# Two-layer attention block with gated second layer, written as a raw five-engine program with software-pipelined head pairs

A Trainium2 kernel in raw Bass, reviewed for correctness before it was run.

## The reference

~~~python
import numpy as np
import jax
import jax.numpy as jnp
def _softmax(x, axis=-1):
    return jax.nn.softmax(x, axis=axis)
def _gelu(x):
    return jax.nn.gelu(x, approximate=True)
def _silu(x):
    return jax.nn.silu(x)
def _sigmoid(x):
    return jax.nn.sigmoid(x)
def _layernorm(x, axis=-1, eps=1e-05):
    m = jnp.mean(x, axis=axis, keepdims=True)
    v = jnp.var(x, axis=axis, keepdims=True)
    return (x - m) / jnp.sqrt(v + eps)
def _scatter_add(tgt, idx, src, axis=0):
    return tgt.at[idx].add(src)
def _segment_sum(src, seg, n):
    return jax.ops.segment_sum(src, seg, n)
kernel_name = 'mk_seq_preln_d1_jaxref_r8_be47e3'
def setup_inputs(seed: int=0):
    np.random.seed(seed)
    _w = jnp.asarray
    def _L0_attn_setup():
        import jax, jax.numpy as jnp
        import numpy as np
        INDIM = 128
        NHEADS = 16
        DK = INDIM // NHEADS
        DV = INDIM // NHEADS
        B, S = (4, 256)
        key = jax.random.key(seed)
        ks = jax.random.split(key, 5)
        x = jax.random.normal(ks[0], (B, S, INDIM), dtype=jnp.float32)
        std_qk = np.sqrt(2.0 / (INDIM + DK)).astype(np.float32)
        std_v = np.sqrt(2.0 / (INDIM + DV)).astype(np.float32)
        Wq = jax.random.normal(ks[1], (NHEADS * DK, INDIM), dtype=jnp.float32) * std_qk
        Wk = jax.random.normal(ks[2], (NHEADS * DK, INDIM), dtype=jnp.float32) * std_qk
        Wv = jax.random.normal(ks[3], (NHEADS * DV, INDIM), dtype=jnp.float32) * std_v
        std_o = np.sqrt(2.0 / (NHEADS * DV + INDIM)).astype(np.float32)
        Wo = jax.random.normal(ks[4], (INDIM, NHEADS * DV), dtype=jnp.float32) * std_o
        bq = jnp.zeros((NHEADS * DK,), jnp.float32)
        bk = jnp.zeros((NHEADS * DK,), jnp.float32)
        bv = jnp.zeros((NHEADS * DV,), jnp.float32)
        bo = jnp.zeros((INDIM,), jnp.float32)
        return {'x': x, 'Wq': Wq, 'bq': bq, 'Wk': Wk, 'bk': bk, 'Wv': Wv, 'bv': bv, 'Wo': Wo, 'bo': bo}
    _L0_attn_in = _L0_attn_setup()
    def _L0_ffn_setup():
        import jax, jax.numpy as jnp
        import numpy as np
        import math
        DIM = 128
        NUM_HEADS = 16
        SHARED_HEADS = 1
        ROUTED_HEADS = 3
        HEAD_DIM = DIM // NUM_HEADS
        B, N = (2, 256)
        key = jax.random.key(seed)
        ks = jax.random.split(key, 16)
        s = 1.0 / math.sqrt(DIM)
        inp = {'x': jax.random.normal(ks[0], (B, N, DIM), dtype=jnp.float32), 'Wq': jax.random.uniform(ks[1], (DIM, DIM), minval=-s, maxval=s), 'bq': jax.random.uniform(ks[2], (DIM,), minval=-s, maxval=s), 'Wk': jax.random.uniform(ks[3], (DIM, DIM), minval=-s, maxval=s), 'bk': jax.random.uniform(ks[4], (DIM,), minval=-s, maxval=s), 'Wv': jax.random.uniform(ks[5], (DIM, DIM), minval=-s, maxval=s), 'bv': jax.random.uniform(ks[6], (DIM,), minval=-s, maxval=s), 'Wp': jax.random.uniform(ks[7], (DIM, DIM), minval=-s, maxval=s), 'bp': jax.random.uniform(ks[8], (DIM,), minval=-s, maxval=s), 'Wr': jax.random.uniform(ks[9], (NUM_HEADS - SHARED_HEADS, DIM), minval=-s, maxval=s), 'br': jax.random.uniform(ks[10], (NUM_HEADS - SHARED_HEADS,), minval=-s, maxval=s), 'Ws': jax.random.uniform(ks[11], (2, DIM), minval=-s, maxval=s), 'bs': jax.random.uniform(ks[12], (2,), minval=-s, maxval=s), 'temperature': jnp.full((NUM_HEADS, 1, 1), float(np.log(np.expm1(1.0 / 0.24))), dtype=jnp.float32), 'query_embedding': 0.02 * jax.random.normal(ks[13], (NUM_HEADS, 1, HEAD_DIM), dtype=jnp.float32)}
        return inp
    _L0_ffn_in = _L0_ffn_setup()
    _d = {'L0_attn_x': _L0_attn_in['x'], 'L0_attn_Wq': _L0_attn_in['Wq'], 'L0_attn_bq': _L0_attn_in['bq'], 'L0_attn_Wk': _L0_attn_in['Wk'], 'L0_attn_bk': _L0_attn_in['bk'], 'L0_attn_Wv': _L0_attn_in['Wv'], 'L0_attn_bv': _L0_attn_in['bv'], 'L0_attn_Wo': _L0_attn_in['Wo'], 'L0_attn_bo': _L0_attn_in['bo'], 'L0_ffn_Wq': _L0_ffn_in['Wq'], 'L0_ffn_bq': _L0_ffn_in['bq'], 'L0_ffn_Wk': _L0_ffn_in['Wk'], 'L0_ffn_bk': _L0_ffn_in['bk'], 'L0_ffn_Wv': _L0_ffn_in['Wv'], 'L0_ffn_bv': _L0_ffn_in['bv'], 'L0_ffn_Wp': _L0_ffn_in['Wp'], 'L0_ffn_bp': _L0_ffn_in['bp'], 'L0_ffn_Wr': _L0_ffn_in['Wr'], 'L0_ffn_br': _L0_ffn_in['br'], 'L0_ffn_Ws': _L0_ffn_in['Ws'], 'L0_ffn_bs': _L0_ffn_in['bs'], 'L0_ffn_temperature': _L0_ffn_in['temperature'], 'L0_ffn_query_embedding': _L0_ffn_in['query_embedding']}
    _x0 = _d['L0_attn_x']
    _d['L0_attn_x'] = jax.random.normal(jax.random.fold_in(jax.random.key(seed), 1), (2, 1024, 128), dtype=_x0.dtype)
    del _x0
    return _d
def reference(L0_attn_x, L0_attn_Wq, L0_attn_bq, L0_attn_Wk, L0_attn_bk, L0_attn_Wv, L0_attn_bv, L0_attn_Wo, L0_attn_bo, L0_ffn_Wq, L0_ffn_bq, L0_ffn_Wk, L0_ffn_bk, L0_ffn_Wv, L0_ffn_bv, L0_ffn_Wp, L0_ffn_bp, L0_ffn_Wr, L0_ffn_br, L0_ffn_Ws, L0_ffn_bs, L0_ffn_temperature, L0_ffn_query_embedding):
    def _L0_attn_ref(x, Wq, bq, Wk, bk, Wv, bv, Wo, bo):
        import jax, jax.numpy as jnp
        import numpy as np
        INDIM = 128
        NHEADS = 16
        DK = INDIM // NHEADS
        DV = INDIM // NHEADS
        B, S = (4, 256)
        b, s, _ = x.shape
        q = (x @ Wq.T + bq).reshape(b, s, NHEADS, DK)
        k = (x @ Wk.T + bk).reshape(b, s, NHEADS, DK)
        v = (x @ Wv.T + bv).reshape(b, s, NHEADS, DV)
        w = jnp.einsum('bshd,bzhd->bhsz', q, k)
        w = w / jnp.sqrt(jnp.float32(DV))
        w = jax.nn.softmax(w, axis=-1)
        vw = jnp.einsum('bhsz,bzhd->bshd', w, v)
        vw = vw.reshape(b, s, NHEADS * DV)
        out = vw @ Wo.T + bo
        return out
    def _L0_ffn_ref(x, Wq, bq, Wk, bk, Wv, bv, Wp, bp, Wr, br, Ws, bs, temperature, query_embedding):
        import jax, jax.numpy as jnp
        import numpy as np
        import math
        DIM = 128
        NUM_HEADS = 16
        SHARED_HEADS = 1
        ROUTED_HEADS = 3
        HEAD_DIM = DIM // NUM_HEADS
        B, N = (2, 256)
        Bsz, Nn, C = x.shape
        H, hd = (NUM_HEADS, HEAD_DIM)
        def heads(W, b):
            y = x @ W.T + b
            return y.reshape(Bsz, Nn, H, hd).transpose(0, 2, 1, 3)
        q = heads(Wq, bq)
        k = heads(Wk, bk)
        v = heads(Wv, bv)
        q_norm = q / jnp.linalg.norm(q, axis=-1, keepdims=True)
        q_scaled = (q_norm + query_embedding[None]) * jax.nn.softplus(temperature)[None]
        attn = jnp.einsum('bhqd,bhkd->bhqk', q_scaled, k) / math.sqrt(hd)
        attn = jax.nn.softmax(attn, axis=-1)
        h = jnp.einsum('bhqk,bhkd->bhqd', attn, v)
        h = h.transpose(0, 2, 1, 3).reshape(Bsz, Nn, C)
        gates = jax.nn.softmax(h @ Wr.T + br, axis=-1)
        _, idx = jax.lax.top_k(gates, ROUTED_HEADS)
        mask = jax.nn.one_hot(idx, H - SHARED_HEADS, dtype=gates.dtype).sum(axis=-2)
        routed_gates = gates * mask * ROUTED_HEADS
        sw = jax.nn.softmax(h @ Ws.T + bs, axis=-1)
        shared_gates = sw * SHARED_HEADS
        weight_0 = sw * 2.0
        shared_gates = weight_0[..., 0:1] * shared_gates
        routed_gates = weight_0[..., 1:2] * routed_gates
        masked_gates = jnp.concatenate([shared_gates, routed_gates], axis=-1)
        out = h * masked_gates.sum(axis=-1, keepdims=True)
        return out @ Wp.T + bp
    x = L0_attn_x
    x = x + _L0_attn_ref(_layernorm(x, axis=-1), L0_attn_Wq, L0_attn_bq, L0_attn_Wk, L0_attn_bk, L0_attn_Wv, L0_attn_bv, L0_attn_Wo, L0_attn_bo)
    x = x + _L0_ffn_ref(_layernorm(x, axis=-1), L0_ffn_Wq, L0_ffn_bq, L0_ffn_Wk, L0_ffn_bk, L0_ffn_Wv, L0_ffn_bv, L0_ffn_Wp, L0_ffn_bp, L0_ffn_Wr, L0_ffn_br, L0_ffn_Ws, L0_ffn_bs, L0_ffn_temperature, L0_ffn_query_embedding)
    return x
_drawn_inputs = setup_inputs
def setup_inputs(seed=0):
    import zlib
    import numpy as np
    out = dict(_drawn_inputs(seed))
    spreads = {'L0_attn_bq': (0.0, 0.315),
     'L0_attn_bk': (0.0, 2.0),
     'L0_attn_bv': (0.0, 0.1),
     'L0_attn_bo': (0.0, 0.1),
     'L0_ffn_temperature': (4.151041507720947, 0.6)}
    factors = {'L0_ffn_bq': 8.0,
     'L0_ffn_bk': 64.0,
     'L0_ffn_Wr': 29.674,
     'L0_ffn_br': 42.551,
     'L0_ffn_Ws': 8.0,
     'L0_ffn_bs': 64.0,
     'L0_ffn_query_embedding': 8.0}
    for name, (base, spread) in spreads.items():
        noise = np.random.default_rng([zlib.crc32(name.encode()), seed]).standard_normal(out[name].shape)
        drawn = base * np.exp(spread * noise) if base else spread * noise
        out[name] = jnp.asarray(drawn.astype(out[name].dtype))
    for name, factor in factors.items():
        out[name] = (out[name] * factor).astype(out[name].dtype)
    return out
~~~

## The kernel

A first version; none has passed the check yet.

The kernel computes both pre-norm attention layers for both batches as four segments of eight head pairs, in one continuous pipeline over 32 pairs. Queries and keys are split into three bf16 parts, and six part products stacked along the contraction recover near-fp32 scores. A cheaper three-product pass finds each row's maximum one to two pairs ahead, and two extra contraction rows subtract it inside the score matmul. Projections, normalisation, output projection and gating are slotted between pairs and reuse the score banks, with hand-counted semaphores ordering everything.

~~~python
import concourse.bass as bass
from concourse import mybir
from contextlib import ExitStack
F32 = mybir.dt.float32
BF16 = mybir.dt.bfloat16
ALU = mybir.AluOpType
ACT = mybir.ActivationFunctionType
AX = mybir.AxisListType
B, S, D, H = 2, 1024, 128, 16
DH = D // H
TILES = S // 128
HALF = 512
PAIRS = H // 2
SEGMENTS = 2 * B
ALL_PAIRS = SEGMENTS * PAIRS
NG = H - 1
TOP = 3
EPS = 1e-5
Q_PART = [0, 0, 1, 0, 2, 1]
K_PART = [0, 1, 0, 2, 0, 1]
COMBOS = len(Q_PART)
CROWS = COMBOS * DH
SROWS = CROWS + 2
MROWS = 3 * DH
VROW = DH + 1
VPAIR = 2 * TILES * VROW
AHEAD = 3
W_COLS = {}
_at = 0
for _name, _n in (("q1", D), ("k1", D), ("v1", D), ("o1", D), ("q2", D), ("k2", D), ("v2", D),
                  ("p2", D + NG + 2), ("ident", D), ("same_head", D)):
    W_COLS[_name] = (_at, _at + _n)
    _at += _n
W_WIDTH = _at
COLS = ["bq1", "bk1", "bq2", "bk2", "qe", "temp"]
R_COLS = {}
_at = 0
for _name, _n in (("bv1", D), ("bo1", D), ("bv2", D), ("bp", D), ("brs", NG + 2)):
    R_COLS[_name] = (_at, _at + _n)
    _at += _n
R_WIDTH = _at
OUTW = D + NG + 2
def moe_attention_program(nc, x, wmat, wcol, wrow, out, qc, kc, os_):
    ctx = ExitStack()
    with ctx:
        def sb(name, shape, dt=F32):
            return ctx.enter_context(nc.sbuf_tensor(name, shape, dt))
        def sem(name):
            return ctx.enter_context(nc.semaphore(name))
        X = sb("X", [128, B, TILES, D])
        W = sb("W", [128, W_WIDTH])
        C = sb("C", [128, len(COLS)])
        R = sb("R", [128, R_WIDTH])
        col = {n: C[:, i:i + 1] for i, n in enumerate(COLS)}
        w = {n: W[:, a:b] for n, (a, b) in W_COLS.items()}
        row = {n: R[:, a:b] for n, (a, b) in R_COLS.items()}
        qbias = sb("qbias", [128, 1])
        head_scale = sb("head_scale", [128, 1])
        soft = sb("soft", [128, 3])
        stats = sb("stats", [128, TILES, 6])
        mv = sb("mv", [128, TILES, 2])
        var = sb("var", [128, TILES])
        lnv = sb("lnv", [128, TILES])
        rs0 = sb("rs0", [128, TILES])
        rst = sb("rst", [128, TILES])
        rstd = sb("rstd", [128, TILES])
        XN = sb("XN", [128, TILES, D])
        XNT = sb("XNT", [128, S])
        QT = sb("QT", [128, S])
        KT = sb("KT", [128, S])
        QR = sb("QR", [128, S])
        QB = sb("QB", [128, 3, S], BF16)
        KB = sb("KB", [128, 3, S], BF16)
        SQ = sb("SQ", [128, S])
        N2 = sb("N2", [128, S])
        LN2 = sb("LN2", [128, S])
        Y = sb("Y", [128, S])
        VA = sb("VA", [128, ALL_PAIRS, VPAIR])
        STQ = sb("STQ", [128, 2, S], BF16)
        STK = sb("STK", [128, 2, S], BF16)
        MXQ = sb("MXQ", [128, 2, S], BF16)
        MXK = sb("MXK", [128, 2, HALF], BF16)
        VR = sb("VR", [128, 2, VPAIR])
        NM = sb("NM", [128, 2, 2 * TILES])
        NB = sb("NB", [2 * TILES, 2, 2, 128], BF16)
        PT = sb("PT", [128, 2, 4, HALF])
        E = sb("E", [128, 2, HALF])
        ON = sb("ON", [128, S])
        DEN = sb("DEN", [128, S])
        RDEN = sb("RDEN", [128, S])
        ONN = sb("ONN", [128, S])
        Z = sb("Z", [128, TILES, OUTW])
        GL = sb("GL", [128, TILES, NG + 2])
        GE = sb("GE", [128, TILES, NG + 2])
        GM = sb("GM", [128, 2, TILES])
        T8 = sb("T8", [128, TILES, 8])
        GS = sb("GS", [128, 2, TILES])
        GR = sb("GR", [128, 2, TILES])
        G3 = sb("G3", [128, 3, TILES])
        SW = sb("SW", [128, TILES, 2])
        gate = sb("gate", [128, TILES])
        ST = ctx.enter_context(nc.psum_tensor("ST", [128, 2, HALF], F32))
        MX = ctx.enter_context(nc.psum_tensor("MX", [128, 2, 2 * HALF], F32))
        PV = ctx.enter_context(nc.psum_tensor("PV", [128, HALF], F32))
        XB = ctx.enter_context(nc.psum_tensor("XB", [128, HALF], F32))
        bank = [ST[:, 0, :], ST[:, 1, :], XB[:, :]]
        x_loaded = [sem(f"x_loaded{b}") for b in range(B)]
        w_loaded = sem("w_loaded")
        ones_ready = sem("ones_ready")
        small_act = sem("small_act")
        small_ready = sem("small_ready")
        ld_mx = [sem(f"ld_mx{u}") for u in range(2)]
        ld_st = [sem(f"ld_st{u}") for u in range(2)]
        ld_m = [sem(f"ld_m{u}") for u in range(2)]
        st_ready, exp_done = sem("st_ready"), sem("exp_done")
        mx_ready, mx_taken = sem("mx_ready"), sem("mx_taken")
        mt_ready, nm_first, nm_ready = sem("mt_ready"), sem("nm_first"), sem("nm_ready")
        pv_done, evac = sem("pv_done"), sem("evac")
        e_store = [sem(f"e_store{u}") for u in range(2)]
        ln_dve, var_ready, rs_act, xn_ready = sem("ln_dve"), sem("var_ready"), sem("rs_act"), sem("xn_ready")
        c_ready, c_act, c_dve = sem("c_ready"), sem("c_act"), sem("c_dve")
        sq_ready, n_ready, n_act = sem("sq_ready"), sem("n_ready"), sem("n_act")
        pool1, pool2 = sem("pool1"), sem("pool2")
        parts_stored = sem("parts_stored")
        on_loaded, e_dve, on_ready = sem("on_loaded"), sem("e_dve"), sem("on_ready")
        biased, e_done = sem("biased"), sem("e_done")
        y_ready, y_taken = sem("y_ready"), sem("y_taken")
        z_ready, z_taken = sem("z_ready"), sem("z_taken")
        g_dve, g_act, out_ready, out_stored = sem("g_dve"), sem("g_act"), sem("out_ready"), sem("out_stored")
        G_STEPS, G_BEFORE = 18, 5
        block = ctx.enter_context(nc.Block())
        def wait(eng, s, value):
            if not isinstance(value, int) or value > 0:
                eng.wait_ge(s, value)
        @block.sync
        def _(sp):
            for b in range(B):
                sp.dma_start(X[:, b], x[b * S:(b + 1) * S].rearrange("(t p) c -> p t c", p=128))\
                  .then_inc(x_loaded[b], 16)
                if b == 0:
                    sp.dma_start(W[:, :], wmat).then_inc(w_loaded, 16)
                    sp.dma_start(C[:, :], wcol).then_inc(w_loaded, 16)
                    sp.dma_start(R[:, :], wrow.to_broadcast([128, R_WIDTH])).then_inc(w_loaded, 16)
            def load_max(p, u):
                for g in range(4):
                    hh, kh = g // 2, g % 2
                    sp.dma_start(MXQ[32 * g:32 * g + MROWS, u, :],
                                 qc[bass.ds(2 * p + hh, 1), 0:MROWS, :]).then_inc(ld_mx[u], 16)
                    sp.dma_start(MXK[32 * g:32 * g + MROWS, u, :],
                                 kc[bass.ds(2 * p + hh, 1), 0:MROWS, kh * HALF:(kh + 1) * HALF])\
                      .then_inc(ld_mx[u], 16)
            def load_scores(p, u):
                for hh in range(2):
                    sp.dma_start(STQ[64 * hh:64 * hh + CROWS, u, :], qc[bass.ds(2 * p + hh, 1)])\
                      .then_inc(ld_st[u], 16)
                    sp.dma_start(STK[64 * hh:64 * hh + CROWS, u, :], kc[bass.ds(2 * p + hh, 1)])\
                      .then_inc(ld_st[u], 16)
                sp.dma_start(VR[:, u, :], VA[:, bass.ds(p, 1), :]).then_inc(ld_st[u], 16)
            def load_shift(u):
                for hh in range(2):
                    for part in range(2):
                        r = 64 * hh + CROWS + part
                        sp.dma_start(STQ[r:r + 1, u, :], NB[TILES * hh:TILES * (hh + 1), u, part, :])\
                          .then_inc(ld_m[u], 16)
            def store_result(p, u):
                for hh in range(2):
                    for qh in range(2):
                        g = 2 * hh + qh
                        sp.dma_start(os_[bass.ds(2 * p + hh, 1), qh], E[32 * g:32 * g + VROW, u, :])\
                          .then_inc(e_store[u], 16)
            def pair(p, u, first=False, left=3):
                if left >= 1:
                    if not first:
                        sp.wait_ge(pv_done, TILES * p)
                    load_scores(p + 1, 1 - u)
                if not first:
                    sp.wait_ge(evac, p)
                    store_result(p - 1, 1 - u)
                if left >= 3:
                    sp.wait_ge(mx_ready, 2 * TILES * (p + 2))
                    load_max(p + 3, 1 - u)
                if left >= 1:
                    sp.wait_ge(nm_ready, p + 2)
                    load_shift(1 - u)
            sp.wait_ge(parts_stored, 2 * COMBOS * 16)
            load_max(0, 0)
            load_max(1, 1)
            sp.wait_ge(ones_ready, 2)
            sp.wait_ge(c_dve, 5)
            load_scores(0, 0)
            sp.wait_ge(nm_ready, 1)
            load_shift(0)
            sp.wait_ge(mx_ready, 2 * TILES)
            load_max(2, 0)
            pair(0, 0, first=True)
            with sp.Fori(0, 2) as k:
                pair(2 * k + 1, 1)
                pair(2 * k + 2, 0)
            for g in range(SEGMENTS - 1):
                sp.wait_ge(parts_stored, 2 * COMBOS * 16 * g + 2 * 2 * COMBOS * 16)
                sp.wait_ge(c_dve, 5 * g + 10)
                with sp.Fori(4 * g + 2, 4 * g + 6) as k:
                    pair(2 * k + 1, 1)
                    pair(2 * k + 2, 0)
            for left in (2, 1, 0):
                p = ALL_PAIRS - 1 - left
                pair(p, p % 2, left=left)
            sp.wait_ge(evac, ALL_PAIRS)
            store_result(ALL_PAIRS - 1, 1)
            for b in range(B):
                sp.wait_ge(out_ready, b + 1)
                sp.dma_start(out[b * S:(b + 1) * S].rearrange("(t p) c -> p t c", p=128), X[:, b])\
                  .then_inc(out_stored, 16)
            sp.wait_ge(out_stored, 16 * B)
            sp.wait_ge(parts_stored, SEGMENTS * 2 * COMBOS * 16)
            for u in range(2):
                sp.wait_ge(e_store[u], ALL_PAIRS // 2 * 64)
        @block.tensor
        def _(pe):
            def maxima(pm, u, qt, loaded=None):
                if loaded is not None:
                    pe.wait_ge(ld_mx[u], loaded)
                for hh in range(2):
                    wait(pe, mx_taken, 2 * TILES * pm + 2 * qt + hh - 1)
                    for kh in range(2):
                        g = 2 * hh + kh
                        last = nc.tensor.matmul(MX[:, hh, kh * HALF:(kh + 1) * HALF],
                                                MXQ[32 * g:32 * g + MROWS, u, qt * 128:(qt + 1) * 128],
                                                MXK[32 * g:32 * g + MROWS, u, :], start=True, stop=True)
                    last.then_inc(mx_ready, 1)
            def turn_maxima(pm, u):
                pe.wait_ge(mx_taken, 2 * TILES * pm + 2 * TILES)
                wait(pe, nm_ready, pm)
                nc.tensor.transpose(XB[0:2 * TILES, 0:128], NM[:, u, :], w["ident"]).then_inc(mt_ready, 1)
            def scores(p, u, s, half):
                for hh in range(2):
                    j = 2 * half + hh
                    n = 4 * TILES * p + 4 * s + j
                    wait(pe, exp_done, n - 1)
                    r = slice(64 * hh, 64 * hh + SROWS)
                    nc.tensor.matmul(ST[:, j % 2, :], STK[r, u, s * 128:(s + 1) * 128],
                                     STQ[r, u, half * HALF:(half + 1) * HALF],
                                     start=True, stop=True).then_inc(st_ready, 1)
            def values(p, u, s):
                pe.wait_ge(exp_done, 4 * TILES * p + 4 * s + 4)
                if s == 0:
                    wait(pe, evac, p)
                for j in range(4):
                    half, hh = j // 2, j % 2
                    g = 2 * hh + half
                    v = (hh * TILES + s) * VROW
                    last = nc.tensor.matmul(PV[32 * g:32 * g + VROW, :], VR[:, u, v:v + VROW],
                                            PT[:, s % 2, j, :], start=(s == 0), stop=(s == TILES - 1))
                last.then_inc(pv_done, 1)
            def pair(p, u, it, first=False, left=2):
                pe.wait_ge(ld_st[u], 80 * it + 80)
                pe.wait_ge(ld_m[u], 64 * it + 64)
                for s in range(TILES):
                    scores(p, u, s, 0)
                    if s < TILES - AHEAD:
                        if left >= 1:
                            maxima(p + 1, 1 - u, s + AHEAD)
                    elif left >= 2:
                        maxima(p + 2, u, s - (TILES - AHEAD),
                               128 * it + 256 if s == TILES - AHEAD else None)
                    scores(p, u, s, 1)
                    if s == TILES - 2 and left >= 1:
                        turn_maxima(p + 1, 1 - u)
                    if s > 0:
                        values(p, u, s - 1)
                    elif not first:
                        values(p - 1, 1 - u, TILES - 1)
            def body(it, first=False, last=False):
                pair(2 * it, 0, it, first, left=1 if last else 2)
                pair(2 * it + 1, 1, it, left=0 if last else 2)
            def settled(pairs):
                wait(pe, exp_done, 4 * TILES * pairs)
                wait(pe, nm_ready, 0 if isinstance(pairs, int) and pairs == 0 else pairs + 1)
            def project(g, layer, pairs):
                settled(pairs)
                pe.wait_ge(xn_ready, g + 1)
                for t in range(TILES):
                    last = nc.tensor.transpose(bank[t // 4][:, t % 4 * 128:(t % 4 + 1) * 128], XN[:, t, :],
                                               w["ident"])
                    if t % 4 == 3:
                        last.then_inc(c_ready, 1)
                pe.wait_ge(c_act, 3 * g + 1)
                nc.tensor.matmul(bank[2], w[f"q{layer}"], XNT[:, 0:HALF], start=True, stop=True)\
                  .then_inc(c_ready, 1)
                pe.wait_ge(c_dve, 5 * g + 1)
                nc.tensor.matmul(bank[0], w[f"q{layer}"], XNT[:, HALF:S], start=True, stop=True)\
                  .then_inc(c_ready, 1)
                nc.tensor.matmul(bank[1], w[f"k{layer}"], XNT[:, 0:HALF], start=True, stop=True)\
                  .then_inc(c_ready, 1)
                pe.wait_ge(c_act, 3 * g + 2)
                nc.tensor.matmul(bank[2], w[f"k{layer}"], XNT[:, HALF:S], start=True, stop=True)\
                  .then_inc(c_ready, 1)
                for n in range(2):
                    if n == 0:
                        pe.wait_ge(c_act, 3 * g + 3)
                    else:
                        pe.wait_ge(c_dve, 5 * g + 2)
                    for t in range(4):
                        k = 4 * n + t
                        last = nc.tensor.matmul(bank[n][:, t * 128:(t + 1) * 128],
                                                XNT[:, k * 128:(k + 1) * 128], w[f"v{layer}"],
                                                start=True, stop=True)
                    last.then_inc(c_ready, 1)
                if layer == 2:
                    pe.wait_ge(c_dve, 5 * g + 3)
                    pe.wait_ge(sq_ready, g - 1)
                    nc.tensor.matmul(bank[2], w["same_head"], SQ[:, 0:HALF], start=True, stop=True)\
                      .then_inc(n_ready, 1)
                    pe.wait_ge(c_dve, 5 * g + 4)
                    nc.tensor.matmul(bank[0], w["same_head"], SQ[:, HALF:S], start=True, stop=True)\
                      .then_inc(n_ready, 1)
                    pe.wait_ge(n_act, 4 * g - 8 + 2)
                pe.wait_ge(c_dve, 5 * g + 5)
            def project_out(b, pairs):
                settled(pairs)
                pe.wait_ge(on_ready, b + 1)
                for t in range(TILES):
                    last = nc.tensor.matmul(bank[t // 4][:, t % 4 * 128:(t % 4 + 1) * 128],
                                            ONN[:, t * 128:(t + 1) * 128], w["o1"], start=True, stop=True)
                    if t % 4 == 3:
                        last.then_inc(y_ready, 1)
                pe.wait_ge(y_taken, 2 * b + 2)
            def project_gates(b, pairs):
                settled(pairs)
                pe.wait_ge(on_ready, B + b + 1)
                for t in range(TILES):
                    last = nc.tensor.matmul(bank[t // 3][:, t % 3 * OUTW:(t % 3 + 1) * OUTW],
                                            ONN[:, t * 128:(t + 1) * 128], w["p2"], start=True, stop=True)
                    if t % 3 == 2 or t == TILES - 1:
                        last.then_inc(z_ready, 1)
                pe.wait_ge(z_taken, 3 * b + 3)
            pe.wait_ge(w_loaded, 48)
            project(0, 1, 0)
            for qt in range(TILES):
                maxima(0, 0, qt, 128 if qt == 0 else None)
            turn_maxima(0, 0)
            for qt in range(AHEAD):
                maxima(1, 1, qt, 128 if qt == 0 else None)
            body(0, first=True)
            body(1)
            project(1, 1, 4)
            for b in range(B):
                with pe.Fori(4 * b + 2, 4 * b + 5) as it:
                    body(it)
                project_out(b, 8 * b + 10)
                body(4 * b + 5)
                project(b + 2, 2, 8 * b + 12)
            with pe.Fori(10, 13) as it:
                body(it)
            project_gates(0, 26)
            with pe.Fori(13, 15) as it:
                body(it)
            body(15, last=True)
            values(ALL_PAIRS - 1, 1, TILES - 1)
            pe.wait_ge(exp_done, 4 * TILES * ALL_PAIRS)
            pe.wait_ge(on_ready, 2 * B)
            for t in range(TILES):
                last = nc.tensor.matmul(bank[t // 3][:, t % 3 * OUTW:(t % 3 + 1) * OUTW],
                                        ONN[:, t * 128:(t + 1) * 128], w["p2"], start=True, stop=True)
                if t % 3 == 2 or t == TILES - 1:
                    last.then_inc(z_ready, 1)
        @block.scalar
        def _(act):
            def pair(p, u, it, first=False):
                for s in range(TILES):
                    step = TILES * p + s
                    for j in range(4):
                        n = 4 * step + j
                        act.wait_ge(st_ready, n + 1)
                        if j == 0:
                            wait(act, pv_done, step - 1)
                        nc.scalar.activation(PT[:, s % 2, j, :], ST[:, j % 2, :], ACT.Exp).then_inc(exp_done, 1)
                    if s == 1 and not first:
                        copy_out(p, 1 - u, 64 * (it - 1 + u))
            def copy_out(pairs, u, stored):
                act.wait_ge(pv_done, TILES * pairs)
                wait(act, e_store[u], stored)
                nc.scalar.copy(E[:, u, :], PV[:, :]).then_inc(evac, 1)
            def body(it, first=False):
                pair(2 * it, 0, it, first)
                pair(2 * it + 1, 1, it)
            def norm(g):
                act.wait_ge(var_ready, g + 1)
                nc.scalar.activation(lnv[:, :], var[:, :], ACT.Ln).then_inc(rs_act, 1)
                act.wait_ge(rs_act, 2 * g + 1)
                nc.scalar.activation(rs0[:, :], lnv[:, :], ACT.Exp, scale=-0.5).then_inc(rs_act, 1)
            def project(g, layer):
                act.wait_ge(c_ready, 8 * g + 1)
                nc.scalar.copy(XNT[:, 0:HALF], bank[0]).then_inc(c_act, 1)
                bias = qbias[:, :] if layer == 1 else col["bq2"]
                scale = DH ** -0.5 if layer == 1 else 1.0
                act.wait_ge(c_ready, 8 * g + 3)
                wait(act, parts_stored, 2 * COMBOS * 16 * g)
                nc.scalar.activation(QT[:, 0:HALF], bank[2], ACT.Identity, bias=bias, scale=scale).then_inc(c_act, 1)
                act.wait_ge(c_ready, 8 * g + 4)
                nc.scalar.activation(QT[:, HALF:S], bank[0], ACT.Identity, bias=bias, scale=scale).then_inc(c_act, 1)
                if layer == 2:
                    r = g - 2
                    for n in range(2):
                        act.wait_ge(n_ready, 2 * r + n + 1)
                        nc.scalar.copy(N2[:, n * HALF:(n + 1) * HALF], bank[2 - 2 * n]).then_inc(n_act, 1)
                    act.wait_ge(n_act, 4 * r + 2)
                    nc.scalar.activation(LN2[:, :], N2[:, :], ACT.Ln).then_inc(n_act, 1)
                    act.wait_ge(n_act, 4 * r + 3)
                    nc.scalar.activation(Y[:, :], LN2[:, :], ACT.Exp, scale=-0.5).then_inc(n_act, 1)
            def gates(b):
                act.wait_ge(g_dve, G_STEPS * b + G_BEFORE)
                nc.scalar.activation(GE[:, :, :], GL[:, :, :], ACT.Exp).then_inc(g_act, 1)
            act.wait_ge(small_ready, 3)
            nc.scalar.activation(soft[:, 1:2], soft[:, 0:1], ACT.Exp, scale=-1.0).then_inc(small_act, 1)
            act.wait_ge(small_act, 1)
            nc.scalar.activation(soft[:, 2:3], soft[:, 1:2], ACT.Ln, bias=1.0).then_inc(small_act, 1)
            norm(0)
            project(0, 1)
            norm(1)
            body(0, first=True)
            body(1)
            project(1, 1)
            for b in range(B):
                with act.Fori(4 * b + 2, 4 * b + 5) as it:
                    body(it)
                norm(b + 2)
                body(4 * b + 5)
                project(b + 2, 2)
            with act.Fori(10, 13) as it:
                body(it)
            gates(0)
            with act.Fori(13, 16) as it:
                body(it)
            copy_out(ALL_PAIRS, 1, 64 * (ALL_PAIRS // 2 - 1))
            gates(1)
        @block.vector
        def _(dve):
            def maximum(pm, u, qt):
                for hh in range(2):
                    dve.wait_ge(mx_ready, 2 * TILES * pm + 2 * qt + hh + 1)
                    c = hh * TILES + qt
                    nc.vector.tensor_reduce(NM[:, u, c:c + 1], MX[:, hh, :], AX.X, ALU.max, negate=True)\
                      .then_inc(mx_taken, 1)
            def split_maxima(pm, u, stored):
                dve.wait_ge(mt_ready, pm + 1)
                wait(dve, ld_m[u], stored)
                nc.vector.tensor_copy(NB[:, u, 0, :], XB[0:2 * TILES, 0:128]).then_inc(nm_first, 1)
                dve.wait_ge(nm_first, pm + 1)
                nc.vector.tensor_tensor(NB[:, u, 1, :], XB[0:2 * TILES, 0:128], NB[:, u, 0, :], ALU.subtract)\
                  .then_inc(nm_ready, 1)
            def pair(p, u, it, left=2):
                for s in range(TILES):
                    if s < TILES - AHEAD:
                        if left >= 1:
                            maximum(p + 1, 1 - u, s + AHEAD)
                    elif left >= 2:
                        maximum(p + 2, u, s - (TILES - AHEAD))
                    if s == TILES - 2 and left >= 1:
                        split_maxima(p + 1, 1 - u, 64 * (it + u))
            def body(it, last=False):
                pair(2 * it, 0, it, left=1 if last else 2)
                pair(2 * it + 1, 1, it, left=0 if last else 2)
            def norm(g, b):
                steps = [0]
                def then(ins):
                    steps[0] += 1
                    ins.then_inc(ln_dve, 1)
                def ready():
                    dve.wait_ge(ln_dve, 6 * g + steps[0])
                Xb = X[:, b] if isinstance(b, int) else X[:, bass.ds(b, 1)].rearrange("p o t c -> p (o t) c")
                for t in range(TILES):
                    last = nc.vector.bn_stats(stats[:, t, :], Xb[:, t, :])
                then(last)
                ready()
                for t in range(TILES):
                    last = nc.vector.bn_aggr(mv[:, t, :], stats[:, t, :])
                then(last)
                ready()
                nc.vector.tensor_scalar(var[:, :], mv[:, :, 1], EPS, None, ALU.add).then_inc(var_ready, 1)
                dve.wait_ge(rs_act, 2 * g + 2)
                dve.wait_ge(var_ready, g + 1)
                then(nc.vector.tensor_tensor(rst[:, :], rs0[:, :], rs0[:, :], ALU.mult))
                ready()
                then(nc.vector.tensor_tensor(rst[:, :], rst[:, :], var[:, :], ALU.mult))
                ready()
                then(nc.vector.tensor_scalar(rst[:, :], rst[:, :], -0.5, 1.5, ALU.mult, ALU.add))
                ready()
                then(nc.vector.tensor_tensor(rstd[:, :], rs0[:, :], rst[:, :], ALU.mult))
                ready()
                wait(dve, c_ready, 8 * g)
                for t in range(TILES):
                    last = nc.vector.tensor_scalar(XN[:, t, :], Xb[:, t, :], mv[:, t, 0:1], rstd[:, t:t + 1],
                                                   ALU.subtract, ALU.mult)
                last.then_inc(xn_ready, 1)
                assert steps[0] == 6
            def project(g, layer):
                dve.wait_ge(c_ready, 8 * g + 2)
                nc.vector.tensor_copy(XNT[:, HALF:S], bank[1]).then_inc(c_dve, 1)
                for n in range(2):
                    dve.wait_ge(c_ready, 8 * g + 5 + n)
                    if n == 0:
                        wait(dve, parts_stored, 2 * COMBOS * 16 * g)
                    nc.vector.tensor_scalar(KT[:, n * HALF:(n + 1) * HALF], bank[1 + n], col[f"bk{layer}"],
                                            None, ALU.add).then_inc(c_dve, 1)
                for n in range(2):
                    dve.wait_ge(c_ready, 8 * g + 7 + n)
                    for t in range(4):
                        k = 4 * n + t
                        where = VA[:, bass.ds(PAIRS * g, PAIRS), :]\
                            .rearrange("p j (e k d) -> p j e k d", e=2, k=TILES)[:, :, :, k, 0:DH]\
                            .rearrange("p j e d -> p (j e) d")
                        last = nc.vector.tensor_tensor(
                            where, bank[n][:, t * 128:(t + 1) * 128].rearrange("p (h d) -> p h d", d=DH),
                            row[f"bv{layer}"].rearrange("p (h d) -> p h d", d=DH), ALU.add)
                    last.then_inc(c_dve, 1)
            def divide(e):
                dve.wait_ge(on_loaded, 64 * e + 64)
                nc.vector.reciprocal(RDEN[:, :], DEN[:, :]).then_inc(e_dve, 1)
                dve.wait_ge(e_dve, e + 1)
                nc.vector.tensor_tensor(ONN[:, :], ON[:, :], RDEN[:, :], ALU.mult).then_inc(on_ready, 1)
            def residual(b):
                dve.wait_ge(biased, b + 1)
                for n in range(2):
                    dve.wait_ge(y_ready, 2 * b + n + 1)
                    Xh = X[:, bass.ds(b, 1), 4 * n:4 * n + 4, :].rearrange("p o t c -> p (o t c)")
                    nc.vector.tensor_tensor(Xh, bank[n], Xh, ALU.add).then_inc(y_taken, 1)
                dve.wait_ge(y_taken, 2 * b + 2)
            def gates(b):
                steps = [0]
                def then(ins):
                    steps[0] += 1
                    ins.then_inc(g_dve, 1)
                    dve.wait_ge(g_dve, G_STEPS * b + steps[0])
                for n in range(3):
                    dve.wait_ge(z_ready, 3 * b + n + 1)
                    m = min(3, TILES - 3 * n)
                    nc.vector.tensor_copy(Z[:, 3 * n:3 * n + m, :],
                                          bank[n][:, 0:m * OUTW].rearrange("p (t c) -> p t c", t=m))\
                      .then_inc(z_taken, 1)
                dve.wait_ge(z_taken, 3 * b + 3)
                then(nc.vector.tensor_tensor(GL[:, :, :], Z[:, :, D:OUTW],
                                             row["brs"].unsqueeze(1).to_broadcast([128, TILES, NG + 2]), ALU.add))
                part = [slice(0, NG), slice(NG, NG + 2)]
                for i in range(2):
                    then(nc.vector.tensor_reduce(GM[:, i, :], GL[:, :, part[i]], AX.X, ALU.max))
                for i in range(2):
                    n = part[i].stop - part[i].start
                    then(nc.vector.tensor_tensor(GL[:, :, part[i]], GL[:, :, part[i]],
                                                 GM[:, i, :].unsqueeze(2).to_broadcast([128, TILES, n]),
                                                 ALU.subtract))
                assert steps[0] == G_BEFORE
                dve.wait_ge(g_act, b + 1)
                for t in range(TILES):
                    last = nc.vector.max(T8[:, t, :], GE[:, t, 0:NG])
                then(last)
                for i in range(2):
                    then(nc.vector.tensor_reduce(GS[:, i, :], GE[:, :, part[i]], AX.X, ALU.add))
                then(nc.vector.reciprocal(GR[:, :, :], GS[:, :, :]))
                then(nc.vector.tensor_reduce(G3[:, 0, :], T8[:, :, 0:TOP], AX.X, ALU.add))
                then(nc.vector.tensor_tensor(G3[:, 0, :], G3[:, 0, :], GR[:, 0, :], ALU.mult))
                then(nc.vector.tensor_tensor(SW[:, :, :], GE[:, :, part[1]],
                                             GR[:, 1, :].unsqueeze(2).to_broadcast([128, TILES, 2]), ALU.mult))
                then(nc.vector.tensor_tensor(G3[:, 1, :], SW[:, :, 0], SW[:, :, 1], ALU.add))
                then(nc.vector.tensor_tensor(G3[:, 1, :], G3[:, 1, :], SW[:, :, 0], ALU.mult))
                then(nc.vector.tensor_tensor(G3[:, 2, :], G3[:, 0, :], SW[:, :, 1], ALU.mult))
                then(nc.vector.tensor_scalar(G3[:, 1, :], G3[:, 1, :], 2.0, None, ALU.mult))
                then(nc.vector.tensor_scalar(G3[:, 2, :], G3[:, 2, :], 2.0 * TOP, None, ALU.mult))
                then(nc.vector.tensor_tensor(gate[:, :], G3[:, 1, :], G3[:, 2, :], ALU.add))
                dve.wait_ge(biased, B + b + 1)
                for t in range(TILES):
                    last = nc.vector.scalar_tensor_tensor(X[:, b, t, :], Z[:, t, 0:D], gate[:, t:t + 1],
                                                          X[:, b, t, :], ALU.mult, ALU.add)
                last.then_inc(out_ready, 1)
                assert steps[0] == G_STEPS, steps[0]
            nc.vector.memset(PV[:, :], 0.0).then_inc(small_ready, 1)
            dve.wait_ge(w_loaded, 48)
            nc.vector.tensor_scalar(qbias[:, :], col["bq1"], DH ** -0.5, None, ALU.mult).then_inc(small_ready, 1)
            nc.vector.scalar_tensor_tensor(soft[:, 0:1], col["temp"], -1.0, col["temp"], ALU.mult, ALU.max)\
              .then_inc(small_ready, 1)
            dve.wait_ge(x_loaded[0], 16)
            norm(0, 0)
            dve.wait_ge(small_act, 2)
            nc.vector.scalar_tensor_tensor(head_scale[:, :], col["temp"], 0.0, soft[:, 2:3], ALU.max, ALU.add)\
              .then_inc(small_ready, 1)
            dve.wait_ge(small_ready, 4)
            nc.vector.tensor_scalar(head_scale[:, :], head_scale[:, :], DH ** -0.5, None, ALU.mult)\
              .then_inc(small_ready, 1)
            dve.wait_ge(ones_ready, 3)
            project(0, 1)
            for qt in range(TILES):
                maximum(0, 0, qt)
            split_maxima(0, 0, 0)
            for qt in range(AHEAD):
                maximum(1, 1, qt)
            dve.wait_ge(x_loaded[1], 16)
            norm(1, 1)
            body(0)
            body(1)
            project(1, 1)
            for b in range(B):
                with dve.Fori(4 * b + 2, 4 * b + 5) as it:
                    body(it)
                divide(b)
                residual(b)
                norm(b + 2, b)
                body(4 * b + 5)
                project(b + 2, 2)
            with dve.Fori(10, 13) as it:
                body(it)
            divide(2)
            gates(0)
            with dve.Fori(13, 15) as it:
                body(it)
            body(15, last=True)
            divide(3)
            gates(1)
        @block.gpsimd
        def _(pool):
            for n, a in enumerate((32, 96)):
                nc.gpsimd.memset(STK[a:a + 32, :, :], 1.0).then_inc(ones_ready, 1)
                pool.wait_ge(ones_ready, n + 1)
            nc.gpsimd.memset(VA[:, :, :], 1.0).then_inc(ones_ready, 1)
            pool.wait_ge(ones_ready, 3)
            pool.wait_ge(w_loaded, 48)
            def split(src, parts, s, done):
                k = [0]
                def then(ins):
                    k[0] += 1
                    ins.then_inc(s, 1)
                    pool.wait_ge(s, done + k[0])
                then(nc.gpsimd.tensor_copy(parts[:, 0, :], src[:, :]))
                then(nc.gpsimd.tensor_tensor(QR[:, :], src[:, :], parts[:, 0, :], ALU.subtract))
                then(nc.gpsimd.tensor_copy(parts[:, 1, :], QR[:, :]))
                then(nc.gpsimd.tensor_tensor(parts[:, 2, :], QR[:, :], parts[:, 1, :], ALU.subtract))
            def store(scratch, parts, order, g):
                rows = scratch[bass.ds(H * g, H)]
                for c, part in enumerate(order):
                    pool.dma_start(rows[:, c * DH:(c + 1) * DH, :], parts[:, part, :]).then_inc(parts_stored, 16)
            def project1(g):
                pool.wait_ge(c_act, 3 * g + 3)
                split(QT, QB, pool1, 8 * g)
                store(qc, QB, Q_PART, g)
                pool.wait_ge(c_dve, 5 * g + 3)
                split(KT, KB, pool1, 8 * g + 4)
                store(kc, KB, K_PART, g)
            def project2(g):
                r = g - 2
                n = 14 * r
                pool.wait_ge(c_act, 3 * g + 3)
                nc.gpsimd.tensor_tensor(SQ[:, :], QT[:, :], QT[:, :], ALU.mult).then_inc(sq_ready, 1)
                pool.wait_ge(c_dve, 5 * g + 3)
                split(KT, KB, pool2, n)
                store(kc, KB, K_PART, g)
                pool.wait_ge(n_act, 4 * r + 4)
                k = [n + 4]
                def then(ins):
                    k[0] += 1
                    ins.then_inc(pool2, 1)
                    pool.wait_ge(pool2, k[0])
                then(nc.gpsimd.tensor_tensor(SQ[:, :], Y[:, :], Y[:, :], ALU.mult))
                then(nc.gpsimd.tensor_tensor(SQ[:, :], SQ[:, :], N2[:, :], ALU.mult))
                then(nc.gpsimd.tensor_scalar(SQ[:, :], SQ[:, :], -0.5, 1.5, ALU.mult, ALU.add))
                then(nc.gpsimd.tensor_tensor(Y[:, :], Y[:, :], SQ[:, :], ALU.mult))
                then(nc.gpsimd.tensor_tensor(QT[:, :], QT[:, :], Y[:, :], ALU.mult))
                then(nc.gpsimd.tensor_scalar(QT[:, :], QT[:, :], col["qe"], head_scale[:, :], ALU.add, ALU.mult))
                split(QT, QB, pool2, k[0])
                store(qc, QB, Q_PART, g)
            def reload(e, b, bias):
                for u in range(2):
                    pool.wait_ge(e_store[u], 256 * e + 256)
                wait(pool, on_ready, e)
                for qh in range(2):
                    here = slice(qh * HALF, (qh + 1) * HALF)
                    src = os_[bass.ds(H * e, H), qh]
                    pool.dma_start(ON[:, here], src[:, 0:DH, :]).then_inc(on_loaded, 16)
                    pool.dma_start(DEN[:, here], src[:, DH:VROW, :].to_broadcast([H, DH, HALF]))\
                        .then_inc(on_loaded, 16)
                Xb = X[:, bass.ds(b, 1)].rearrange("p o t c -> p (o t) c")
                nc.gpsimd.tensor_tensor(Xb, Xb, row[bias].unsqueeze(1).to_broadcast([128, TILES, D]), ALU.add)\
                  .then_inc(biased, 1)
            project1(0)
            project1(1)
            for b in range(B):
                pool.wait_ge(xn_ready, b + 1)
                reload(b, b, "bo1")
                project2(b + 2)
            for b in range(B):
                pool.wait_ge(xn_ready, B + b + 1)
                reload(B + b, b, "bp")
_INS = ["x", "wmat", "wcol", "wrow"]
def kernel(**inputs):
    import numpy as np
    import concourse.bacc as bacc
    from concourse.bass_utils import run_bass_kernel_spmd
    a = {n: np.asarray(v) for n, v in inputs.items()}
    L1 = {n: a["L0_attn_" + n] for n in ("x", "Wq", "bq", "Wk", "bk", "Wv", "bv", "Wo", "bo")}
    L2 = {n: a["L0_ffn_" + n] for n in ("Wq", "bq", "Wk", "bk", "Wv", "bv", "Wp", "bp", "Wr", "br", "Ws", "bs",
                                         "temperature", "query_embedding")}
    f = np.float32
    eye = np.eye(D, dtype=f)
    heads = np.kron(np.eye(H, dtype=f), np.ones((DH, DH), f))
    arrays = {
        "x": np.ascontiguousarray(L1["x"].reshape(B * S, D)),
        "wmat": np.ascontiguousarray(np.concatenate(
            [L1["Wq"].T, L1["Wk"].T, L1["Wv"].T, L1["Wo"].T, L2["Wq"].T, L2["Wk"].T, L2["Wv"].T,
             L2["Wp"].T, L2["Wr"].T, L2["Ws"].T, eye, heads], axis=1)),
        "wcol": np.ascontiguousarray(np.stack(
            [L1["bq"], L1["bk"], L2["bq"], L2["bk"], L2["query_embedding"].reshape(D),
             np.repeat(L2["temperature"].reshape(H), DH)], axis=1)),
        "wrow": np.ascontiguousarray(np.concatenate(
            [L1["bv"], L1["bo"], L2["bv"], L2["bp"], L2["br"], L2["bs"]]).reshape(1, R_WIDTH)),
    }
    nc = bacc.Bacc("TRN2", target_bir_lowering=False, num_devices=1)
    args = [nc.dram_tensor(n, arrays[n].shape, F32, kind="ExternalInput").ap() for n in _INS]
    args.append(nc.dram_tensor("out", (B * S, D), F32, kind="ExternalOutput").ap())
    args.append(nc.dram_tensor("q_parts", (SEGMENTS * H, CROWS, S), BF16).ap())
    args.append(nc.dram_tensor("k_parts", (SEGMENTS * H, CROWS, S), BF16).ap())
    args.append(nc.dram_tensor("head_sums", (SEGMENTS * H, 2, VROW, HALF), F32).ap())
    moe_attention_program(nc, *args)
    r = run_bass_kernel_spmd(nc, [arrays], core_ids=[0])
    return np.asarray(r.results[0]["out"]).reshape(B, S, D)
~~~

## The check

The check is the build for the chip, then a run in the instruction-level simulator with its race detector on. The run must end, and the outputs must be finite and agree with the reference within bounds. The ways it can end:

A. it passes
B. a data race: two accesses to the same memory (SBUF, PSUM or DRAM) that nothing orders, a PSUM bank conflict among them
C. a semaphore race: a wait that different increments can meet, or an increment or clear that is not ordered with a wait and can change what the wait sees
D. deadlock or hang: instructions wait on each other for ever, whether the build finds the cycle, the simulator stops, or the run times out
E. NaN or inf turns up in an output or on the way
F. wrong values: finite, but they differ from the reference by more than the check allows
G. a read of memory that was never written or still holds another tile's data, or an access out of bounds
H. the build refuses the kernel: no space, an operand or instruction that the hardware rules do not allow, or a check of the builder such as low-precision accumulation
I. the chip stops the program with an error

## The review, before the run

**Space.** PSUM holds ST 2 + MX 4 + PV 1 + XB 1 = 8 banks. SBUF is roughly 150 KiB per partition. Both fit.

**Score pipeline.**
- ST has two slots. Score n waits `exp_done` n-1, so exp n-2 has read its bank.
- PT has two slots. ACT waits `pv_done` ≥ step-1, so step-2 has been consumed.
- `values` at s=0 waits `evac` ≥ p, and ACT's copy needs `pv_done` ≥ 8p, which PE issued at s=0, and the slot's earlier stores on `e_store`, which SP issued before it loaded this pair's operands. There is no cycle.
- The copy reads all 128 PV rows. Rows 9–31 of each quadrant come from the initial memset, ordered through `small_ready` 3, ACT and `exp_done`.
- The four PV groups sit in four different quadrants. By the Trainium skill's PSUM page, one group's start flag therefore does not clear another's bits.

**Maxima.**
- MX[hh] reuse waits `mx_taken` n-1. The four row tiles write four different banks.
- NM[u] is rewritten only after DVE has waited `mt_ready` for its transpose.
- XB is rewritten after `nm_ready` ≥ pm.
- For NB, `64*(it+u)` equals the number of completed shift loads on the other slot: `it` for u=0, `it+1` for u=1.

**Loads.**
- `ld_mx[u]` ≥ 128·it+256 is load number it+2 on that slot, which is pair p+2.
- `load_max(p+3)` waits `mx_ready` 16(p+2), so pair p+1 has finished with the slot.
- `load_scores(p+1)` waits `pv_done` 8p, which frees STQ, STK and VR.
- Every DMA semaphore is waited at a full batch, and the next batch on it is issued only after some engine's wait for the full batch before it.
- E slots: `64*(it-1+u)` matches the earlier stores, and 960 for the last one is right.

**Segment boundaries.**
- SP waits `parts_stored` 192(g+2) and `c_dve` 5(g+2) before pair 8g+5, whose `load_max` fetches pair 8g+8.
- PE runs project(1), (2), (3) before pairs 4, 12 and 20. SP's previous pairs (4, 12, 20) supply the next pair's data without that wait, so nothing is circular.
- `reload` e needs pairs up to 8e+7 stored. The last is stored in SP pair 8e+8, and PE reaches pair 8e+9 before it blocks on `on_ready`. The last reload follows pair 31.

**Project.**
- There are eight `c_ready`, three `c_act` and five `c_dve` per segment, and each bank rewrite waits for its reader.
- QT, KT, QB and KB reuse is covered by `parts_stored` 192·g in ACT and DVE.
- In layer 2, bank 2 waits 5g+3, bank 0 waits 5g+4, and `n_act` rises by four per segment. `pool2` rises by 14.
- `settled` frees ST and XB. The final gate matmuls skip it, but pair 31's `ld_m` wait already implies `nm_ready` 32.

**X and gates.**
- The Pool bias add waits `xn_ready`. `residual` and `gates` wait `biased` 1–2 and 3–4.
- ONN reuse follows `y_ready` or `z_ready`.
- Gate steps count 5 and then 18. Z uses 3·145 = 435 columns, inside one bank.
- `2*sw0*(sw0+sw1) + 6*sw1*top3` matches the reference.

**Layout and numerics.**
- Head h = 2j+e in VA, g = 2hh+half in PV, and the NB flattening (tile-major queries) all agree.
- STK rows 48–49 and 112–113 are ones, and STQ gets both shift rows, so nothing unwritten is read.
- The maximum omits three small products. The same shift enters numerator and denominator and cancels.
- Softplus, the Newton-refined inverse square root and the population variance match the reference.

**Same-engine hazards.** DVE, ACT and Pool read-after-write steps each carry a wait. Write-after-read on Z between the two `gates` calls is covered by waits as well: in the bodies between them DVE waits `nm_first` on its own later copy.

**Least trust.** The builder is the weakest place. DMAs pair APs of different rank or shape (`rows[:, c * DH:(c + 1) * DH, :]` is [16, 8, 1024] against [128, 1024]; NB [8, 128] goes to one STQ row). Matmuls also start at partition 96 without naming a tile position. The skill's TensorE page lists 96 as a legal start, and element order agrees in every DMA.

Chances: A 64%, B 8%, C 4%, D 5%, E 2%, F 6%, G 2%, H 8%, I 1%.

Forecast: A

## The result

The version passed the check.

## Why

The version passed the build, the simulator and the race detector. No earlier try and no run with a part left out is shown, so the reasons below are read from the code. Each slip named was not run.

**Score banks.** `wait(pe, exp_done, n - 1)` lets PE write score n only when n−1 exps are complete, so exp n−2 has read bank `j % 2`. A bound one lower would let PE overwrite a bank still being read. Among the score matmuls a bank also keeps one row tile: ST slot 0 comes from rows 0–49 and slot 1 from rows 64–113.

**PV hand-over.** PE order in pair p, trip s = 1, is both score halves, then `values(p, u, 0)`, which waits `evac` p. ACT copies after its own s = 1 exps, waiting `act.wait_ge(pv_done, TILES * pairs)`. PE met that count at s = 0 with the previous pair's last values. Had the copy stood at s = 2, ACT would first need scores that PE issues only after `values` has its `evac`, and both would wait for ever.

**Maxima and shifts.** PE and DVE walk the same (pair, tile) order, so `mx_ready` and `mx_taken` stay in step. For NB, `64 * (it + u)` counts earlier shift loads on the slot: `it` loads on slot 1 when u = 0, and `it + 1` on slot 0 when u = 1. The same order also holds through PE: it waits `ld_m[u]` at the start of the pair that uses the slot, and the transpose whose `mt_ready` DVE awaits comes one pair later. The DVE wait is therefore a second guard, and dropping the `+ u` alone would not open a race here.

**Operand slots.** `load_max(p + 3, 1 - u)` waits `mx_ready` 16(p+2), which ends pair p+1's use of that slot. PE's matching wait is `128 * it + 256`, the (it+2)th load of eight DMAs. `load_scores` waits `pv_done` 8p, so the other slot's scores and values are finished. Each DMA semaphore is waited on at whole batches.

**Segment boundaries.** Before pair 8g+5, SP waits `parts_stored` 192(g+2). That pair is the first to fetch maxima operands of segment g+1. PE projects segment g+1 before pair 4, 12 or 20, and SP has already served that pair without this wait. Moving the SP wait one pair earlier would, for g = 0, make SP hold pair 5's score operands back until Pool's stores of the new parts had landed; it would cost overlap and need a new cycle check.

**Result reload.** `pool.wait_ge(e_store[u], 256 * e + 256)` needs pair 8e+7 stored, which for segments 0 to 2 happens in SP pair 8e+8. For segments 0 to 2, PE runs through pair 8e+9 before blocking on `on_ready`. Blocking before pair 8e+8 would deadlock, since PE issues pair 8e+7's last values there.

**Unwritten bytes.** The copy to E reads all 128 PV rows, but matmuls write nine per quadrant. `nc.vector.memset(PV[:, :], 0.0)` fills the rest, and `small_ready` through ACT and `exp_done` orders it before PE. Without it the copy would read unwritten PSUM.

**Numerics.** Six bf16 products keep the leading score terms. The shift comes from three products and two bf16 rows, but is the same for all keys of a query, so its error cancels between numerator and denominator.

The result gives no error sizes, so the margin to the bounds is not known. It also does not settle which orderings would survive a changed schedule or another shape.

## On a chip

The ScalarE page of the Trainium skill gives exp a 400 ULP generation budget, and the kernel uses Exp for every softmax and Ln with Exp for the inverse square roots. Newton steps in the code correct the inverse square roots, but not the softmax. No chip run is shown, so speed and the bounds on silicon stay open.

## The review in hindsight

The forecast was right. The deciding step was placing each blocking wait in the other engines' order: PE reaching pair 8e+9 before it blocks on `on_ready`, and SP serving pairs 4, 12 and 20 before its segment wait. With the per-slot counts such as `64*(it-1+u)`, that closed the deadlock and reuse questions from lines of code.

Two small flaws are real. The SBUF figure, "roughly 150 KiB", is loose: the listed tensors add up to about 140 KiB. The conclusion does not change.

The review also never closed Pool's read of `head_scale` in `project2`. Pool has no wait on the fifth `small_ready`. The order comes indirectly: DVE writes `head_scale` before any `c_dve` increment, and Pool waits `c_dve` 5g+3.

The place it trusted least, the builder's handling of unequal-rank DMA patterns and matmuls starting at partition 96, proved acceptable to the build and the check.

## What to carry to other kernels

In a hand-synchronised pipeline, write each reuse wait as "how many earlier uses of this slot are complete" and check the formula for both slot parities and for the first and last trips. Where work is slotted between loop bodies, list what each engine has already issued before it blocks there; look for an instruction that the wait needs, directly or through other engines, and that stands after the block. When a copy covers more rows than the matmuls write, find the line that fills the rest and what orders it.
